# A change to a kernel

A Trainium2 kernel in raw Bass. Each change is traced through the code before it is run; then its result is given, and at the end why.

## The inputs

From the reference program:

~~~python
kernel_name = 'mk_dlrm_tower_d1_rec_r8_28bdd8'
~~~

The reference program's inputs, by name, type and shape:

~~~text
r_dense_t: float32 [512, 256]
ids: int32 [512, 26]
tbl_0: float32 [1250, 64]
tbl_1: float32 [12500, 64]
tbl_2: float32 [12500, 64]
tbl_3: float32 [1250, 64]
tbl_4: float32 [12500, 64]
tbl_5: float32 [1250, 64]
tbl_6: float32 [1250, 64]
tbl_7: float32 [1000, 64]
tbl_8: float32 [1250, 64]
tbl_9: float32 [1250, 64]
tbl_10: float32 [1000, 64]
tbl_11: float32 [1250, 64]
tbl_12: float32 [1250, 64]
tbl_13: float32 [1000, 64]
tbl_14: float32 [1000, 64]
tbl_15: float32 [125000, 64]
tbl_16: float32 [125000, 64]
tbl_17: float32 [1000, 64]
tbl_18: float32 [12500, 64]
tbl_19: float32 [1250, 64]
tbl_20: float32 [1250, 64]
tbl_21: float32 [1000, 64]
tbl_22: float32 [125000, 64]
tbl_23: float32 [12500, 64]
tbl_24: float32 [12500, 64]
tbl_25: float32 [1000, 64]
W_top1: float32 [768, 512]
b_top1: float32 [512]
W_top2: float32 [512, 256]
b_top2: float32 [256]
W_top3: float32 [256, 1]
L0_rec_Wd: float32 [128, 256]
L0_rec_gd: float32 [128]
L0_rec_bd: float32 [128]
L0_rec_Ws: float32 [128, 64]
L0_rec_gs: float32 [128]
L0_rec_bs: float32 [128]
L0_rec_Wsi: float32 [32, 26]
L0_rec_gsi: float32 [32]
L0_rec_bsi: float32 [32]
L0_rec_Wl: float32 [512, 528]
L0_rec_gl: float32 [512]
L0_rec_bl: float32 [512]
~~~

## The kernel

This version passes the check below. Parts that the changes do not touch are left out, as marked.

~~~python
from contextlib import ExitStack
import numpy as np
import concourse.bass as bass
from concourse import mybir
ALU = mybir.AluOpType
ACT = mybir.ActivationFunctionType
AX_X = mybir.AxisListType.X
F32 = mybir.dt.float32
BF16 = mybir.dt.bfloat16
I32 = mybir.dt.int32
P = 128
EPS = 1e-5
B = 512
NF = 26
D = 64
E = 128
PR = 32
DENSE = 256
OUT = 512
KEPT = 384
H1 = 512
H2 = 256
GROUP = 128
NG = B // GROUP
TILES = GROUP * NF // P
PAIRS = TILES // 2
HALF = TILES // 2
QS = 16
QUARTERS = GROUP // QS
BLOCKS = QUARTERS // 2
QUAD = 4 * D
ITEMS = 2 * PR + 3
SLOTS = QS // 4
NB = GROUP // 4
KC = PR // 8
ROW_ONE, ROW_S, ROW_XS = 32, 64, 96
ROWS_X = ROW_XS + 1
def span(k):
    return P * k // NF, (P * k + P - 1) // NF
SPANS = [span(k)[1] - span(k)[0] + 1 for k in range(HALF)]
AT = [sum(SPANS[:k]) for k in range(HALF)]
NSPAN = sum(SPANS)
def pieces(k):
    lo, hi = span(k)
    out = []
    for c in range(BLOCKS):
        a, b = max(lo, QS * c), min(hi, QS * c + QS - 1)
        if a <= b:
            out.append((c, (a - QS * c) * PR, (b - a + 1) * PR, (AT[k] + a - lo) * PR))
    return out
LAST_PAIR = [(QS * NF * (c + 1) - 1) // P for c in range(BLOCKS)]
FIRST_PAIR = [QS * NF * c // P for c in range(BLOCKS)]
STEPS = NG * PAIRS
QUADS = STEPS // 2
QUADS_AHEAD = 3
TICKS = 4
START, END = -24, 150
def pairs_at(tick, lag, n=STEPS):
    k, rest = divmod(tick - lag, TICKS)
    return [k] if rest == 0 and 0 <= k < n else []
def quads_at(tick, lag):
    return [k // 2 for k in pairs_at(tick, lag) if k % 2 == 0]
def blocks_at(tick, lag):
    return [BLOCKS * (k // PAIRS) + c for k in pairs_at(tick, lag) for c in range(BLOCKS) if LAST_PAIR[c] == k % PAIRS]
def groups_at(tick, lag, n=NG):
    return [g for g in range(n) if TICKS * PAIRS * (g + 1) + lag == tick]
def gram_entry(p, k):
    i, c = p % PR, KC * (p // PR) + k
    return None if i == c else (i, c) if i > c else (PR - 1 - i, PR - 1 - c)
STACKING = 16 * 4 * 4
ACT_PARTS = [(1, 1), (1, 2), (1, 3), (3, 2), (3, 3)]
POOL_PARTS = [(2, 0), (2, 1), (2, 2), (2, 3)]
DVE_PARTS = [(a, r) for a in range(4) for r in range(4) if (a, r) not in ACT_PARTS + POOL_PARTS]
EARLY = NB // 2
NTU, NPC = 2, 2
def wait_if_any(eng, semaphore, value):
    if value > 0:
        eng.wait_ge(semaphore, value)
def dlrm_tower(nc, t):
    ctx = ExitStack()
    with ctx:
        def sb(name, shape, dt=F32):
            return ctx.enter_context(nc.sbuf_tensor(name, shape, dt))
        def pb(name, shape):
            return ctx.enter_context(nc.psum_tensor(name, shape, F32))
        def sem(name):
            return ctx.enter_context(nc.semaphore(name))
# ... lines 88 to 94 left out
        u_ms = sb("u_ms", [P, 2, 4])
        u_sd = sb("u_sd", [P, 2, 4])
        u_r = sb("u_r", [P, 2, 4])
        cs = sb("cs", [P, 2, QS, PR])
        ysq = sb("ysq", [P, 2, QS, PR])
        y_ms = sb("y_ms", [P, 2, 2, QS])
        y_sd = sb("y_sd", [P, 2, 2, QS])
        y_r = sb("y_r", [P, 2, 2, QS])
        T = sb("T", [P, GROUP // 2, ITEMS])
        gram = sb("gram", [P, 2, ITEMS, NB])
        z = [sb(f"z{i}", [P, 2, 4, KC, NB]) for i in range(2)]
        zm = [sb(f"zm{i}", [P, KC, 4, NB]) for i in range(2)]
        zx = [sb(f"zx{i}", [P, 4, NB]) for i in range(2)]
        f_bn = sb("f_bn", [P, 6])
        f_mv = sb("f_mv", [P, 2])
        f_sd = sb("f_sd", [P, 1])
        f_r = sb("f_r", [P, 1])
        znorm = sb("znorm", [P, KEPT])
        zT = sb("zT", [P, KEPT // P, GROUP])
        dense1 = sb("dense1", [P, H1 // P, (NG - 1) * GROUP])
        h1 = sb("h1", [P, H1 // P, GROUP])
        h2 = sb("h2", [P, H2 // P, GROUP])
        y_row = sb("y_row", [1, B])
        wbd = sb("wbd", [P, NSPAN, PR])
        proj_w = sb("proj_w", [P, P + E])
        ident = proj_w[:, 0:P]
        wsT = proj_w[:, P:]
        wc = sb("wc", [P, P])
        mbd = sb("mbd", [P, P])
        wg = sb("wg", [P, E])
        comb_w = sb("comb_w", [P, HALF * PR + NSPAN + E + 2])
        wsi_rows = comb_w[:, 0:HALF * PR].rearrange("p (k c) -> p k c", c=PR)
        in_span = comb_w[:, HALF * PR:HALF * PR + NSPAN]
        gs_b = comb_w[:, HALF * PR + NSPAN:HALF * PR + NSPAN + E]
        gdbd = comb_w[:, HALF * PR + NSPAN + E:]
        wsi_m = sb("wsi_m", [P, HALF])
        ws_m = sb("ws_m", [P, 1])
        bias9 = sb("bias9", [P, E + PR])
        sel9 = sb("sel9", [P, 3, E + PR])
        part = sb("part", [P, 3, E + PR], BF16)
        rest = sb("rest", [P, 2, E + PR])
        chosen = sb("chosen", [P, 3, E + PR])
        acc9 = sb("acc9", [P, E + PR])
        bias_l = sb("bias_l", [P, E], BF16)
        bias_r = sb("bias_r", [P, QS, PR], BF16)
        wdT = sb("wdT", [P, DENSE // P, E])
        wd_m = sb("wd_m", [P, DENSE // P])
        denseT = sb("denseT", [P, DENSE // P, B])
        xsq = sb("xsq", [P, NG, E])
        x_ms = sb("x_ms", [P, NG])
        x_sd = sb("x_sd", [P, NG])
        x_r = sb("x_r", [P, NG])
        x_rows = sb("x_rows", [P, NG, E])
        xT = sb("xT", [P, B])
        xs = sb("xs", [P, NG, 4, NB])
        wl = sb("wl", [P, KC, OUT])
        wlx = sb("wlx", [PR, OUT])
        wl5 = sb("wl5", [P, OUT])
        gb = sb("gb", [P, 4, KC])
        gg = sb("gg", [P, 4, KC])
        sel = sb("sel", [P, 2, KC, PR])
        fold = sb("fold", [P, KC, ROWS_X])
        fold_b = sb("fold_b", [P, KC, PR])
        foldx = sb("foldx", [PR, ROWS_X])
        gbsi = sb("gbsi", [PR, 2])
        mask = sb("mask", [P, KC], I32)
        glbl = sb("glbl", [P, 2, KEPT // P])
        w1 = sb("w1", [P, (KEPT + DENSE) // P, H1])
        b1 = sb("b1", [P, H1 // P])
        w2 = sb("w2", [P, H1 // P, H2])
        b2 = sb("b2", [P, H2 // P])
        w3 = sb("w3", [P, H2 // P])
        ones = sb("ones", [P, P])
        eps = sb("eps", [P, 1])
        warm = sb("warm", [P, 1])
        TU = [pb(f"tu{i}", [P, 512]) for i in range(NTU)]
        PC = [pb(f"pc{i}", [P, QS, PR]) for i in range(NPC)]
        PY = [pb(f"py{i}", [P, QS, PR]) for i in range(2)]
        PZ = pb("pz", [P, 512])
        PZv = PZ[:, 0:SLOTS * ITEMS].rearrange("p (b c) -> p c b", c=ITEMS)
        PF = pb("pf", [P, 512])
        l_ids = sem("l_ids")
        l_proj = sem("l_proj")
        l_comb = sem("l_comb")
        l_nine = sem("l_nine")
        l_dense = sem("l_dense")
        l_late = sem("l_late")
        rows_ready = sem("rows_ready")
        gathered = [sem(f"gathered{pair}") for pair in range(STEPS)]
        consts_ready = sem("consts_ready")
        t_done = sem("t_done")
        wc_done = sem("wc_done")
        m_done = sem("m_done")
        v_done = sem("v_done")
        c_done = sem("c_done")
        y_done = sem("y_done")
        z_done = sem("z_done")
        f_done = sem("f_done")
        tz_done = sem("tz_done")
        m1_done = sem("m1_done")
        m2_done = sem("m2_done")
        m3_done = sem("m3_done")
        x_done = sem("x_done")
        sc_done = sem("sc_done")
        sc_ready = sem("sc_ready")
        xs_done = sem("xs_done")
        xt_done = sem("xt_done")
        w5_done = sem("w5_done")
        d1_done = sem("d1_done")
        embT_ready = sem("embT_ready")
        wc_ready = sem("wc_ready")
        mbd_ready = sem("mbd_ready")
        u_sd_ready = sem("u_sd_ready")
        cs_ready = sem("cs_ready")
        ysq_ready = sem("ysq_ready")
        y_sd_ready = sem("y_sd_ready")
        xcol_ready = sem("xcol_ready")
        gram_ready = sem("gram_ready")
        f_sd_ready = sem("f_sd_ready")
        zT_ready = sem("zT_ready")
        h1_ready = sem("h1_ready")
        h2_ready = sem("h2_ready")
        y_ready = sem("y_ready")
        x_ms_ready = sem("x_ms_ready")
        xT_ready = sem("xT_ready")
        x_sd_ready = sem("x_sd_ready")
        xs_ready = sem("xs_ready")
        zx_xs_ready = sem("zx_xs_ready")
        wl5_ready = sem("wl5_ready")
        d1_ready = sem("d1_ready")
        dve_setup = sem("dve_setup")
        wsT_ready = sem("wsT_ready")
        wbd_ready = sem("wbd_ready")
        wsi_ready = sem("wsi_ready")
        wd_ready = sem("wd_ready")
        bias_ready = sem("bias_ready")
        x_r_ready = sem("x_r_ready")
        x_rows_ready = sem("x_rows_ready")
        wl_ready = sem("wl_ready")
        fold_ready = sem("fold_ready")
        wg_ready = sem("wg_ready")
        multiplied = sem("multiplied")
        u_sum_ready = sem("u_sum_ready")
        u_ms_ready = sem("u_ms_ready")
        u_r_ready = sem("u_r_ready")
        scaled = sem("scaled")
        y_ms_ready = sem("y_ms_ready")
        y_r_ready = sem("y_r_ready")
        T_ready = sem("T_ready")
        f_bn_ready = sem("f_bn_ready")
        f_mv_ready = sem("f_mv_ready")
        f_r_ready = sem("f_r_ready")
        znorm_ready = sem("znorm_ready")
        h1_sum_ready = sem("h1_sum_ready")
        stacked = [sem(f"stacked{i}") for i in range(2)]
        late_stacked = sem("late_stacked")
        linear_ready = sem("linear_ready")
        turned = sem("turned")
        merged = sem("merged")
        stored = sem("stored")
        def f_bank(g):
            return PF if g < NG - 1 else PY[0][:, :, :].rearrange("p b c -> p (b c)")
        def folded(g, a, r, columns):
            at = PR * (a % 2) + KC * r
            of = gram[PR * a:PR * a + PR, g % 2, at:at + KC, columns]
            row, k, column = of.ap
            return bass.AP(of.tensor, of.offset, [row, (NB * (PR - KC - 2 * KC * r), 2), k, column])
        def layer1(g, m):
            return PF[:, P * m:P * m + P] if g < NG - 1 else [*TU, *(c[:, :, :].rearrange("p b c -> p (b c)") for c in PC)][m][:, 0:P]
        def layer2(g, m):
            return PF[:, P * m:P * m + P] if g < NG - 1 else [PF, PZ][m][:, 0:P]
        def layer3(g):
            return PF[0:1, 0:GROUP] if g < NG - 1 else TU[0][0:1, 0:GROUP]
        block = ctx.enter_context(nc.Block())
        @block.sync
        def _(sp):
            sp.dma_start(index_parts[:, :], t["index_parts"]).then_inc(l_ids, 16)
            sp.dma_start(proj_w[:, :], t["proj_w"]).then_inc(l_proj, 16)
            sp.dma_start(bias9[:, 0:E], t["bs"].partition_broadcast(P)).then_inc(l_nine, 16)
            sp.dma_start(sel9[:, :, :], t["sel9"]).then_inc(l_nine, 16)
            sp.wait_ge(gathered[5], 32)
            for dst, src in ((wl, "wl"), (wlx, "wlx"), (gb, "gb"), (sel, "sel"), (gbsi, "gbsi"), (mask, "mask"),
                             (glbl, "glbl"), (w1, "w1"), (b1, "b1"), (w2, "w2"), (b2, "b2"), (w3, "w3")):
                sp.dma_start(dst[tuple(slice(None) for _ in dst.shape)], t[src]).then_inc(l_late, 16)
            def stack(g, samples):
                sp.wait_ge(gram_ready, g * QUARTERS + samples.stop // SLOTS)
                wait_if_any(sp, f_done, g - 1)
                for a in range(4):
                    for r in range(4):
                        sp.dma_start(z[g % 2][PR * r:PR * r + PR, :, a, :, samples], folded(g, a, r, samples)).then_inc(stacked[g % 2], 16)
            for g in range(NG - 1):
                stack(g, slice(0, NB))
            sp.wait_ge(y_ready, NG)
            sp.dma_start(t["out"].rearrange("b one -> one b"), y_row[:, :]).then_inc(stored, 16)
            sp.wait_ge(stored, 16)
        @block.gpsimd
        def _(pool):
            pool.memset(eps[:, :], EPS).then_inc(consts_ready, 1)
            pool.memset(ones[:, :], 1.0).then_inc(consts_ready, 1)
            pool.memset(mbd[:, :], 0.0).then_inc(consts_ready, 1)
            pool.wait_ge(l_ids, 16)
            def gather(pairs):
                for pair in pairs:
                    g, j = divmod(pair, PAIRS)
                    if pair % 2 == 0:
                        wait_if_any(pool, t_done, pair // 2 + 1 - QUADS_AHEAD)
                    for half in range(2):
                        pool.indirect_dma_start(
                            emb[:, 2 * pair + half, :], None, t["tables"],
                            bass.IndirectOffsetOnAxis(ap=rows_at[:, 2 * g + half, j:j + 1], axis=0),
                        ).then_inc(gathered[pair], 16)
            pool.tensor_tensor(rows_at[:, :, :], ids.rearrange("p (h k) -> p h k", k=HALF),
                               bases.unsqueeze(1).to_broadcast([P, NG * TILES // HALF, HALF]),
                               ALU.add).then_inc(rows_ready, 1)
            pool.wait_ge(rows_ready, 1)
            gather(range(6))
            pool.memset(T[:, :, ITEMS - 1:ITEMS], 1.0).then_inc(consts_ready, 1)
            pool.memset(fold[:, :, :], 0.0).then_inc(consts_ready, 1)
            pool.memset(foldx[:, :], 0.0).then_inc(consts_ready, 1)
            for i in range(2):
                pool.memset(zx[i][:, :, :], 0.0).then_inc(consts_ready, 1)
            pool.wait_ge(consts_ready, 8)
            for i in range(2):
                pool.memset(zx[i][ROW_ONE:ROW_ONE + 1, :, :], 1.0).then_inc(consts_ready, 1)
            gather(range(6, STEPS))
            last = NG - 1
            pool.wait_ge(gram_ready, NG * QUARTERS - QUARTERS // 2)
            pool.wait_ge(f_done, last - 1)
            for a in range(4):
                for r in range(4):
                    pool.tensor_copy(z[last % 2][PR * r:PR * r + PR, :, a, :, 0:EARLY], folded(last, a, r, slice(0, EARLY)))
            pool.wait_ge(gram_ready, NG * QUARTERS)
            for a, r in POOL_PARTS:
                i = pool.tensor_copy(z[last % 2][PR * r:PR * r + PR, :, a, :, EARLY:], folded(last, a, r, slice(EARLY, NB)))
            i.then_inc(late_stacked, 1)
        @block.tensor
        def _(pe):
            def transposes(i):
                for half in range(2):
                    pe.wait_ge(gathered[2 * i + half], 32)
                    if half == 0:
                        wait_if_any(pe, multiplied, i + 1 - NTU)
                    if half == 0 and i == 0:
                        pe.wait_ge(l_proj, 16)
                    if half == 0 and i == 1:
                        pe.wait_ge(mbd_ready, 1)
                    mm = pe.transpose(TU[i % NTU][:, P * half:P * half + P],
                                      emb[:, 4 * i + 2 * half:4 * i + 2 * half + 2, :].rearrange("p t d -> p (t d)"), ident)
                mm.then_inc(t_done, 1)
            def spread_products(i):
                pe.wait_ge(embT_ready, i + 1)
                if i == 0:
                    pe.wait_ge(mbd_ready, 1)
                for half in range(2):
                    mm = pe.matmul(TU[i % NTU][:, QUAD + P * half:QUAD + P * half + P],
                                   embT[:, i % 2, P * half:P * half + P], mbd[:, :], start=True, stop=True)
                mm.then_inc(v_done, 1)
            def combine(step):
                g, j = divmod(step, PAIRS)
                pe.wait_ge(scaled, (g * PAIRS + j) // 2 + 1)
                if g == 0:
                    pe.wait_ge(wbd_ready, j + 1)
                of = emb[:, 2 * (g * PAIRS + j):2 * (g * PAIRS + j) + 2, :].rearrange("p t d -> p (t d)")
                for c, col, n, at in pieces(j):
                    m = BLOCKS * g + c
                    first = j == FIRST_PAIR[c]
                    if first:
                        wait_if_any(pe, cs_ready, m + 1 - NPC)
                    mm = pe.matmul(PC[m % NPC][:, :, :].rearrange("p b c -> p (b c)")[:, col:col + n], of,
                                   wbd[:, :, :].rearrange("p b c -> p (b c)")[:, at:at + n],
                                   start=first, stop=col + n == QS * PR, skip_group_check=True)
                    if j == LAST_PAIR[c]:
                        mm.then_inc(c_done, 1)
            def project(m):
                pe.wait_ge(cs_ready, m + 1)
                wait_if_any(pe, T_ready, 2 * m)
                if m == 0:
                    pe.wait_ge(bias_ready, 1)
                    pe.wait_ge(wg_ready, 1)
                for half in range(2):
                    at = slice(D * half, D * half + D)
                    pe.matmul(PY[half][:, :, :].rearrange("p b c -> p (b c)"), bias_l[at, :],
                              bias_r[at, :, :].rearrange("p b c -> p (b c)"),
                              start=True, stop=False, skip_group_check=True)
                for half in range(2):
                    at = slice(D * half, D * half + D)
                    mm = pe.matmul(PY[half][:, :, :].rearrange("p b c -> p (b c)"), wg[at, :],
                                   cs[at, m % 2, :, :].rearrange("p b c -> p (b c)"),
                                   start=False, stop=True, skip_group_check=True)
                mm.then_inc(y_done, 1)
            def gram_products(m, half):
                pe.wait_ge(T_ready, 2 * m + half + 1)
                if m % BLOCKS == 0 and half == 0:
                    pe.wait_ge(xcol_ready, m // BLOCKS + 1)
                wait_if_any(pe, gram_ready, 2 * m + half)
                at = QS // 2 * (2 * (m % BLOCKS) + half)
                for b in range(SLOTS):
                    for h in range(2):
                        of = T[:, at + 2 * b + h, :]
                        mm = pe.matmul(PZ[2 * PR * h:2 * PR * h + 2 * PR, ITEMS * b:ITEMS * (b + 1)],
                                       of[:, 0:2 * PR], of, start=True, stop=True)
                mm.then_inc(z_done, 1)
            def flat_layer(g, k):
                if k == 0:
                    pe.wait_ge(merged, g + 1)
                    pe.wait_ge(zx_xs_ready, g + 1)
                    if g < NG - 1:
                        wait_if_any(pe, y_ready, g)
                    if g == 0:
                        pe.wait_ge(d1_ready, H1 // P)
                        pe.wait_ge(wl5_ready, 1)
                        pe.wait_ge(wl_ready, KC)
                if k < KC:
                    pe.matmul(f_bank(g)[:, :], zm[g % 2][:, k, :, :].rearrange("p a b -> p (a b)"), wl[:, k, :],
                              start=(k == 0), stop=False)
                else:
                    pe.wait_ge(linear_ready, g + 1)
                    pe.matmul(f_bank(g)[:, :], zx[g % 2][0:ROWS_X, :, :].rearrange("p a b -> p (a b)"), wl5[0:ROWS_X, :],
                              start=False, stop=True).then_inc(f_done, 1)
            def z_transposes(g):
                pe.wait_ge(znorm_ready, g + 1)
                for c in range(KEPT // P):
                    mm = pe.transpose(f_bank(g)[:, P * c:P * c + P], znorm[:, P * c:P * c + P], ident)
                mm.then_inc(tz_done, 1)
            def dense_layer(m):
                if m == 0:
                    pe.wait_ge(l_late, 16 * 12)
                    pe.wait_ge(wl5_ready, 1)
                wait_if_any(pe, d1_ready, m)
                for c in range(DENSE // P):
                    mm = pe.matmul(PF[:, 0:(NG - 1) * GROUP], w1[:, 3 + c, P * m:P * m + P], denseT[:, c, 0:(NG - 1) * GROUP],
                                   start=(c == 0), stop=(c == DENSE // P - 1))
                mm.then_inc(d1_done, 1)
            def mlp1(g, m):
                pe.wait_ge(zT_ready, g + 1)
                for c in range(3):
                    mm = pe.matmul(layer1(g, m), w1[:, c, P * m:P * m + P], zT[:, c, :], start=(c == 0), stop=(c == 2))
                if m == H1 // P - 1:
                    mm.then_inc(m1_done, 1)
            def mlp1_dense(g, m):
                for c in (3, 4):
                    pe.matmul(layer1(g, m), w1[:, c, P * m:P * m + P], denseT[:, c - 3, GROUP * g:GROUP * (g + 1)],
                              start=(c == 3), stop=False)
            def mlp1_rest(g, m):
                pe.wait_ge(zT_ready, g + 1)
                for c in range(3):
                    mm = pe.matmul(layer1(g, m), w1[:, c, P * m:P * m + P], zT[:, c, :], start=False, stop=(c == 2))
                mm.then_inc(m1_done, 1)
            def mlp2(g):
                if g < NG - 1:
                    pe.wait_ge(h1_ready, g + 1)
                    for m in range(H2 // P):
                        for c in range(H1 // P):
                            mm = pe.matmul(layer2(g, m), w2[:, c, P * m:P * m + P], h1[:, c, :],
                                           start=(c == 0), stop=(c == H1 // P - 1))
                else:
                    pe.wait_ge(y_ready, g)
                    for c in range(H1 // P):
                        pe.wait_ge(h1_ready, g + c + 1)
                        for m in range(H2 // P):
                            mm = pe.matmul(layer2(g, m), w2[:, c, P * m:P * m + P], h1[:, c, :],
                                           start=(c == 0), stop=(c == H1 // P - 1))
                mm.then_inc(m2_done, 1)
            def mlp3(g):
                pe.wait_ge(h2_ready, g + 1)
                for c in range(H2 // P):
                    mm = pe.matmul(layer3(g), w3[:, c:c + 1], h2[:, c, :],
                                   start=(c == 0), stop=(c == H2 // P - 1))
                mm.then_inc(m3_done, 1)
            def bias_sums():
                pe.wait_ge(consts_ready, 2)
                pe.wait_ge(wsi_ready, 1)
                pe.matmul(PZ[:, 0:PR], ones[0:NF, :], wsi_rows[0:NF, 0, :], start=True, stop=True).then_inc(sc_done, 1)
            def spread_matrix():
                pe.wait_ge(l_proj, 16)
                pe.wait_ge(wsT_ready, 1)
                pe.transpose(TU[1][:, 0:P], wsT, ident).then_inc(wc_done, 1)
                pe.wait_ge(wc_ready, 1)
                pe.matmul(TU[1][:, P:2 * P], wc[:, :], wc[:, :], start=True, stop=True).then_inc(m_done, 1)
            def x_projected():
                pe.wait_ge(wd_ready, 1)
                pe.wait_ge(l_dense, 32)
                for g in range(NG):
                    for c in range(DENSE // P):
                        mm = pe.matmul(PF[:, E * g:E * g + E], denseT[:, c, GROUP * g:GROUP * (g + 1)], wdT[:, c, :],
                                       start=(c == 0), stop=(c == DENSE // P - 1))
                mm.then_inc(x_done, 1)
            def x_transposes():
                pe.wait_ge(x_rows_ready, 1)
                for g in range(NG):
                    mm = pe.transpose(PF[:, GROUP * g:GROUP * (g + 1)], x_rows[:, g, :], ident)
                mm.then_inc(xt_done, 1)
            def x_sums():
                pe.wait_ge(xT_ready, 1)
                pe.matmul(PF[0:1, :], ones[:, 0:1], xT[:, :], start=True, stop=True).then_inc(xs_done, 1)
            def folded_weights():
                pe.wait_ge(fold_ready, 1)
                pe.wait_ge(xs_ready, 1)
                for k in range(KC):
                    pe.matmul(PF[0:ROWS_X, :], fold[:, k, :], wl[:, k, :], start=(k == 0), stop=False)
                pe.matmul(PF[0:ROWS_X, :], foldx[:, :], wlx[:, :], start=False, stop=True).then_inc(w5_done, 1)
            for tick in range(START, END):
                for g in groups_at(tick, 41, NG - 2):
                    flat_layer(g, 1)
                for g in groups_at(tick, 88, NG - 2):
                    mlp3(g)
                for m in blocks_at(tick, 2):
                    project(m)
                for g in groups_at(tick, 48, NG - 2):
                    flat_layer(g, 3)
                for g in groups_at(tick, 57, NG - 2):
                    z_transposes(g)
                for g in groups_at(tick, 48, NG - 2):
                    flat_layer(g, 4)
                for m in pairs_at(tick, 45, H1 // P):
                    dense_layer(m)
                for step in pairs_at(tick, -2):
                    combine(step)
                for g in groups_at(tick, 66, NG - 2):
                    mlp1(g, 1)
                for g in groups_at(tick, 84, NG - 2):
                    mlp2(g)
                if tick == -2:
                    x_transposes()
                for g in groups_at(tick, 68, NG - 2):
# ... lines 520 to 548 left out
            flat_layer(last - 2, 3)
            combine(STEPS - 14)
            flat_layer(last - 2, 4)
            gram_products(end - 5, 0)
# ... lines 553 to 555 left out
            transposes(QUADS - 4)
            combine(STEPS - 13)
            gram_products(end - 5, 1)
            combine(STEPS - 12)
            mlp1(last - 2, 0)
            mlp1(last - 2, 1)
            mlp1(last - 2, 2)
            combine(STEPS - 11)
            mlp1(last - 2, 3)
            gram_products(end - 4, 0)
            spread_products(QUADS - 4)
            transposes(QUADS - 3)
            combine(STEPS - 10)
            gram_products(end - 4, 1)
            spread_products(QUADS - 3)
            combine(STEPS - 9)
            project(end - 3)
            mlp2(last - 2)
            transposes(QUADS - 2)
            combine(STEPS - 8)
            combine(STEPS - 7)
            spread_products(QUADS - 2)
            combine(STEPS - 6)
            combine(STEPS - 5)
            project(end - 2)
            transposes(QUADS - 1)
            gram_products(end - 3, 0)
            combine(STEPS - 4)
            combine(STEPS - 3)
            mlp3(last - 2)
            gram_products(end - 3, 1)
# ... lines 587 to 592 left out
            flat_layer(last - 1, 2)
            combine(STEPS - 2)
            combine(STEPS - 1)
            flat_layer(last - 1, 3)
            flat_layer(last - 1, 4)
# ... lines 598 to 626 left out
        def _(act):
# ... lines 628 to 630 left out
            def spread_matrix():
                act.wait_ge(wc_done, 1)
                act.activation(wc[:, :], TU[1][:, 0:P], ACT.Copy, scale=float(E) ** -0.5).then_inc(wc_ready, 1)
                act.wait_ge(m_done, 1)
                act.wait_ge(consts_ready, 3)
                act.activation(mbd[0:D, 0:D], TU[1][0:D, P:P + D], ACT.Copy)
                act.activation(mbd[D:P, D:P], TU[1][D:P, P + D:2 * P], ACT.Copy).then_inc(mbd_ready, 1)
            def embT_copy(i):
                act.wait_ge(t_done, i + 1)
                act.activation(embT[:, i % 2, :], TU[i % NTU][:, 0:QUAD], ACT.Copy).then_inc(embT_ready, 1)
            def u_spread(i):
                act.wait_ge(u_ms_ready, i + 1)
                act.activation(u_sd[:, i % 2, :], u_ms[:, i % 2, :], ACT.Sqrt).then_inc(u_sd_ready, 1)
            def c_copy(m):
                act.wait_ge(c_done, m + 1)
                wait_if_any(act, y_done, m - 1)
                act.activation(cs[:, m % 2, :, :], PC[m % NPC][:, :, :], ACT.Copy).then_inc(cs_ready, 1)
            def y_square(m):
                act.wait_ge(y_done, m + 1)
                for half in range(2):
                    act.activation(ysq[:, half, :, :], PY[half][:, :, :], ACT.Square,
                                   scale=float(PR) ** -0.5).then_inc(ysq_ready, 1)
            def y_spread(m):
                act.wait_ge(y_ms_ready, 2 * m + 2)
                act.activation(y_sd[:, m % 2, :, :], y_ms[:, m % 2, :, :], ACT.Sqrt, bias=eps[:, :]).then_inc(y_sd_ready, 1)
            def gram_copy(m, half):
                g, q = m // BLOCKS, 2 * (m % BLOCKS) + half
                act.wait_ge(z_done, 2 * m + half + 1)
                wait_if_any(act, stacked[g % 2], STACKING * (g // 2))
                act.activation(gram[:, g % 2, :, SLOTS * q:SLOTS * (q + 1)], PZv,
                               ACT.Copy).then_inc(gram_ready, 1)
            def x_columns(g):
                wait_if_any(act, z_done, g * QUARTERS)
                act.activation(T[:, :, 2 * PR:2 * PR + 2].rearrange("p (b h) s -> p b h s", h=2),
                               xT[:, GROUP * g:GROUP * (g + 1)].rearrange("p (h s b) -> p b h s", h=2, s=2), ACT.Copy).then_inc(xcol_ready, 1)
            def x_sums_copy(g):
                act.wait_ge(consts_ready, 10)
                act.wait_ge(xs_ready, 1)
                wait_if_any(act, f_done, g - 1)
                act.activation(zx[g % 2][ROW_XS:ROW_XS + 1, :, :].rearrange("p a b -> p (a b)"),
                               xs[ROW_XS:ROW_XS + 1, g, :, :].rearrange("p a b -> p (a b)"),
                               ACT.Copy).then_inc(zx_xs_ready, 1)
            def f_spread(g):
                act.wait_ge(f_mv_ready, g + 1)
                act.activation(f_sd[:, :], f_mv[:, 1:2], ACT.Sqrt, bias=eps[:, :]).then_inc(f_sd_ready, 1)
            def z_scaled(g):
                act.wait_ge(l_late, 16 * 12)
                act.wait_ge(tz_done, g + 1)
                for c in range(KEPT // P):
                    a = act.activation(zT[:, c, :], f_bank(g)[:, P * c:P * c + P], ACT.Identity, scale=glbl[:, 0, c:c + 1], bias=glbl[:, 1, c:c + 1])
                a.then_inc(zT_ready, 1)
            def dense_copy(m):
                if m == 0:
                    act.wait_ge(l_late, 16 * 12)
                act.wait_ge(d1_done, m + 1)
                act.activation(dense1[:, m, :], PF[:, 0:(NG - 1) * GROUP], ACT.Identity, bias=b1[:, m:m + 1]).then_inc(d1_ready, 1)
            def h1_relu(g):
                if g < NG - 1:
                    act.wait_ge(h1_sum_ready, g + 1)
                    act.activation(h1[:, :, :], h1[:, :, :], ACT.Relu).then_inc(h1_ready, 1)
                else:
                    for m in range(H1 // P):
                        act.wait_ge(m1_done, g + m + 1)
                        act.activation(h1[:, m, :], layer1(g, m), ACT.Relu, bias=b1[:, m:m + 1]).then_inc(h1_ready, 1)
            def scale_wl(k):
                act.wait_ge(w5_done, 1)
                act.wait_ge(fold_ready, 1)
                act.activation(wl[:, k, :], wl[:, k, :], ACT.Copy, scale=gg[:, 0, k:k + 1]).then_inc(wl_ready, 1)
            def h2_relu(g):
                act.wait_ge(m2_done, g + 1)
                for m in range(H2 // P):
                    a = act.activation(h2[:, m, :], layer2(g, m), ACT.Relu, bias=b2[:, m:m + 1])
                a.then_inc(h2_ready, 1)
            def y_copy(g):
                act.wait_ge(m3_done, g + 1)
                act.activation(y_row[0:1, GROUP * g:GROUP * (g + 1)], layer3(g),
                               ACT.Copy).then_inc(y_ready, 1)
            def xs_copy():
                act.wait_ge(xs_done, 1)
                act.activation(xs[ROW_XS:ROW_XS + 1, :, :, :].rearrange("p g a b -> p (g a b)"), PF[0:1, :],
                               ACT.Copy).then_inc(xs_ready, 1)
            def wl5_copy():
                act.wait_ge(w5_done, 1)
                act.activation(wl5[0:ROWS_X, :], PF[0:ROWS_X, :], ACT.Copy).then_inc(wl5_ready, 1)
            def late_stack(g, samples):
                act.wait_ge(gram_ready, QUARTERS * (g + 1))
                for a, r in ACT_PARTS:
                    i = act.activation(z[g % 2][PR * r:PR * r + PR, :, a, :, samples], folded(g, a, r, samples), ACT.Copy)
                i.then_inc(late_stacked, 1)
            def x_spread():
                act.wait_ge(x_done, 1)
                for g in range(NG):
                    a = act.activation(xsq[:, g, :], PF[:, E * g:E * g + E], ACT.Square, scale=float(E) ** -0.5,
                                       accum_out=x_ms[:, g:g + 1])
                a.then_inc(x_ms_ready, 1)
                act.wait_ge(x_ms_ready, 1)
                act.activation(x_sd[:, :], x_ms[:, :], ACT.Sqrt, bias=eps[:, :]).then_inc(x_sd_ready, 1)
            def x_scaled():
                act.wait_ge(l_comb, 16)
                act.wait_ge(xt_done, 1)
                act.activation(xT[:, :], PF[:, :], ACT.Identity, scale=gdbd[:, 0:1],
                               bias=gdbd[:, 1:2]).then_inc(xT_ready, 1)
            act.wait_ge(consts_ready, 2)
            act.activation(warm[:, :], eps[:, :], ACT.Sqrt)
            for tick in range(START, END):
# ... lines 736 to 832 left out
        def _(dve):
            steps = [0]
            def chain(ins):
                steps[0] += 1
                ins.then_inc(dve_setup, 1)
                dve.wait_ge(dve_setup, steps[0])
# ... lines 839 to 852 left out
            def place(k):
                if k == 0:
                    dve.wait_ge(wsi_ready, 1)
                n = SPANS[k]
                dve.tensor_tensor(wbd[:, AT[k]:AT[k] + n, :], wsi_rows[:, k, :].unsqueeze(1).to_broadcast([P, n, PR]),
                                  in_span[:, AT[k]:AT[k] + n].unsqueeze(2).to_broadcast([P, n, PR]),
                                  ALU.mult).then_inc(wbd_ready, 1)
            def x_normalised():
                dve.wait_ge(x_sd_ready, 1)
                dve.reciprocal(x_r[:, :], x_sd[:, :]).then_inc(x_r_ready, 1)
                dve.wait_ge(x_r_ready, 1)
                dve.tensor_tensor(x_rows[:, :, :], PF[:, :].rearrange("p (g e) -> p g e", e=E),
                                  x_r[:, :].unsqueeze(2).to_broadcast([P, NG, E]), ALU.mult).then_inc(x_rows_ready, 1)
            def fold_weights():
                dve.wait_ge(l_late, 16 * 12)
                dve.wait_ge(consts_ready, 10)
                ga, gB, ba, bB = (gb[:, i, :] for i in range(4))
                chain(dve.tensor_tensor(gg[:, 0, :], ga, gB, ALU.mult))
# ... lines 871 to 873 left out
                chain(dve.tensor_tensor(fold_b[:, :, :], sel[:, 1, :, :],
                                        gg[:, 2, :].unsqueeze(2).to_broadcast([P, KC, PR]), ALU.mult))
                to = fold[:, :, ROW_S:ROW_S + PR]
                chain(dve.tensor_tensor(to, sel[:, 0, :, :], gg[:, 1, :].unsqueeze(2).to_broadcast([P, KC, PR]), ALU.mult))
                chain(dve.tensor_tensor(to, to, fold_b[:, :, :], ALU.add))
                chain(dve.tensor_scalar(fold[:, :, ROW_ONE:ROW_ONE + 1], gg[:, 3, :].unsqueeze(2), float(E), None,
                                        ALU.mult))
                chain(dve.tensor_scalar(foldx[:, 0:PR], ident[0:PR, 0:PR], gbsi[:, 0:1], None, ALU.mult))
                dve.tensor_copy(foldx[:, ROW_XS:ROW_XS + 1], gbsi[:, 1:2]).then_inc(fold_ready, 1)
            def first_layer_sums(g):
                dve.wait_ge(m1_done, g + 1)
                dve.wait_ge(d1_ready, H1 // P)
                wait_if_any(dve, m2_done, g)
                dve.tensor_tensor(h1[:, :, :], PF[:, :].rearrange("p (m b) -> p m b", b=GROUP),
                                  dense1[:, :, GROUP * g:GROUP * (g + 1)], ALU.add).then_inc(h1_sum_ready, 1)
            def centre_ws():
                dve.wait_ge(l_proj, 16)
                chain(dve.tensor_reduce(ws_m[:, :], wsT, AX_X, ALU.add))
                chain(dve.tensor_scalar(ws_m[:, :], ws_m[:, :], -1.0 / E, None, ALU.mult))
                dve.tensor_tensor(wsT, wsT, ws_m[:, :].to_broadcast([P, E]), ALU.add).then_inc(wsT_ready, 1)
            def centre_wsi():
                dve.wait_ge(l_comb, 16)
                chain(dve.tensor_reduce(wsi_m[:, :], wsi_rows, AX_X, ALU.add))
                chain(dve.tensor_scalar(wsi_m[:, :], wsi_m[:, :], -1.0 / PR, None, ALU.mult))
                dve.tensor_tensor(wsi_rows, wsi_rows, wsi_m[:, :].unsqueeze(2).to_broadcast([P, HALF, PR]),
                                  ALU.add).then_inc(wsi_ready, 1)
            def centre_wd():
                dve.wait_ge(l_dense, 32)
                chain(dve.tensor_reduce(wd_m[:, :], wdT[:, :, :], AX_X, ALU.add))
                chain(dve.tensor_scalar(wd_m[:, :], wd_m[:, :], -1.0 / E, None, ALU.mult))
                dve.tensor_tensor(wdT[:, :, :], wdT[:, :, :], wd_m[:, :].unsqueeze(2).to_broadcast([P, DENSE // P, E]),
                                  ALU.add).then_inc(wd_ready, 1)
            def gamma_weights():
                dve.wait_ge(wsT_ready, 1)
                dve.wait_ge(l_comb, 16)
                dve.tensor_tensor(wg[:, :], wsT, gs_b, ALU.mult).then_inc(wg_ready, 1)
            def u_sums(i):
                dve.wait_ge(v_done, i + 1)
                dve.tensor_tensor(prod[:, i % 2, :], TU[i % NTU][:, QUAD:2 * QUAD],
                                  emb[:, 4 * i:4 * i + 4, :].rearrange("p t d -> p (t d)"), ALU.mult).then_inc(multiplied, 1)
                dve.wait_ge(multiplied, i + 1)
                dve.tensor_reduce(u_sum[:, i % 2, :], prod[:, i % 2, :].rearrange("p (t d) -> p t d", d=D), AX_X,
                                  ALU.add).then_inc(u_sum_ready, 1)
                dve.wait_ge(u_sum_ready, i + 1)
                dve.tensor_scalar(u_ms[:, i % 2, :], u_sum[:, i % 2, :], 0.0, EPS, ALU.max, ALU.add).then_inc(u_ms_ready, 1)
            def scale_rows(i):
                dve.wait_ge(u_sd_ready, i + 1)
                dve.reciprocal(u_r[:, i % 2, :], u_sd[:, i % 2, :]).then_inc(u_r_ready, 1)
                dve.wait_ge(u_r_ready, i + 1)
                rows = emb[:, 4 * i:4 * i + 4, :]
                dve.tensor_tensor(rows, rows, u_r[:, i % 2, :].unsqueeze(2).to_broadcast([P, 4, D]),
                                  ALU.mult).then_inc(scaled, 1)
            def y_sums(m):
                for half in range(2):
                    dve.wait_ge(ysq_ready, 2 * m + half + 1)
                    dve.tensor_reduce(y_ms[:, m % 2, half, :], ysq[:, half, :, :], AX_X, ALU.add).then_inc(y_ms_ready, 1)
            def normalise(m):
                dve.wait_ge(y_sd_ready, m + 1)
                dve.reciprocal(y_r[:, m % 2, :, :], y_sd[:, m % 2, :, :]).then_inc(y_r_ready, 1)
                dve.wait_ge(y_r_ready, m + 1)
                at = QS * (m % BLOCKS)
                for half in range(2):
                    to = T[:, at + QS // 2 * half:at + QS // 2 * (half + 1), 0:2 * PR].rearrange("p b (s c) -> p b s c", s=2)
                    dve.tensor_tensor(to, PY[half][:, :, :].rearrange("p (b s) c -> p b s c", s=2),
                                      y_r[:, m % 2, half, :].rearrange("p (b s) -> p b s", s=2).unsqueeze(3)
                                      .to_broadcast([P, QS // 2, 2, PR]), ALU.mult).then_inc(T_ready, 1)
            def merge(g):
                if g < NG - 1:
                    dve.wait_ge(stacked[g % 2], STACKING * (g // 2 + 1))
                else:
                    dve.wait_ge(late_stacked, 3)
                dve.stream_shuffle(zm[g % 2][:, ::-1, :, :].rearrange("p k a b -> p a k b"), z[g % 2][:, 1, :, :, :],
                                   [PR - 1 - i for i in range(PR)]).then_inc(turned, 1)
                dve.wait_ge(turned, g + 1)
                dve.copy_predicated(zm[g % 2][:, :, :, :], mask[:, :].unsqueeze(2).unsqueeze(3).to_broadcast([P, KC, 4, NB]),
                                    z[g % 2][:, 0, :, :, :].rearrange("p a k b -> p k a b")).then_inc(merged, 1)
            def late_stack(g, samples):
                dve.wait_ge(gram_ready, QUARTERS * (g + 1))
                for a, r in DVE_PARTS:
                    i = dve.tensor_copy(z[g % 2][PR * r:PR * r + PR, :, a, :, samples], folded(g, a, r, samples))
                i.then_inc(late_stacked, 1)
            def z_stats(g):
                dve.wait_ge(f_done, g + 1)
                dve.bn_stats(f_bn[:, :], f_bank(g)[:, :]).then_inc(f_bn_ready, 1)
                dve.wait_ge(f_bn_ready, g + 1)
                dve.bn_aggr(f_mv[:, :], f_bn[:, :]).then_inc(f_mv_ready, 1)
            def z_normalised(g):
                dve.wait_ge(f_sd_ready, g + 1)
                dve.reciprocal(f_r[:, :], f_sd[:, :]).then_inc(f_r_ready, 1)
                dve.wait_ge(f_r_ready, g + 1)
                dve.tensor_scalar(znorm[:, :], f_bank(g)[:, 0:KEPT], f_mv[:, 0:1], f_r[:, :],
                                  ALU.subtract, ALU.mult).then_inc(znorm_ready, 1)
            def linear_features(g, a):
                if a == 0:
                    dve.wait_ge(gram_ready, (g + 1) * QUARTERS)
                    wait_if_any(dve, f_done, g - 1)
                of = gram[PR * a:PR * a + PR, g % 2, :, :]
                dve.tensor_copy(zx[g % 2][0:PR, a, :], of[:, 2 * PR + a % 2, :])
                i = dve.tensor_copy(zx[g % 2][ROW_S:ROW_S + PR, a, :], of[:, ITEMS - 1, :])
                if a == 3:
                    i.then_inc(linear_ready, 1)
# ... lines 975 to 1054 left out
def layouts(inputs):
# ... lines 1056 to 1072 left out
    out["comb_w"] = np.concatenate([wsi_rows.reshape(P, HALF * PR), in_span, np.tile(a["L0_rec_gs"], (P, 1)),
# ... lines 1074 to 1106 left out
def kernel(**inputs):
    import concourse.bacc as bacc
    from concourse.bass_utils import run_bass_kernel_spmd
    nc = bacc.Bacc("TRN2", target_bir_lowering=False, num_devices=1)
    arrays = {f"{k}_dram": v for k, v in layouts(inputs).items()}
    t = {k[:-5]: nc.dram_tensor(k, v.shape, mybir.dt.from_np(v.dtype), kind="ExternalInput").ap()
         for k, v in arrays.items()}
    t["out"] = nc.dram_tensor("y_dram", (B, 1), F32, kind="ExternalOutput").ap()
    dlrm_tower(nc, t)
    r = run_bass_kernel_spmd(nc, [arrays], core_ids=[0])
    return r.results[0]["y_dram"]
~~~

## The check

Each version is built for the chip and then run in the instruction-level simulator with its race detector on. The run must end, and the outputs must be finite and agree with the reference within bounds. A version can fail by a data race, a semaphore race, a deadlock, NaN or inf, wrong values, a read of memory that it has not written, or a refusal by the build. The simulator fills memory that was never written with NaN and refuses most reads of bytes that still belong to an earlier tile.

## Change 1, to the kernel above

~~~diff
--- before.py
+++ after.py
@@ -292,6 +292,15 @@
             pool.memset(eps[:, :], EPS).then_inc(consts_ready, 1)
             pool.memset(ones[:, :], 1.0).then_inc(consts_ready, 1)
             pool.memset(mbd[:, :], 0.0).then_inc(consts_ready, 1)
+            pool.memset(T[:, :, ITEMS - 1:ITEMS], 1.0).then_inc(consts_ready, 1)
+            pool.memset(fold[:, :, :], 0.0).then_inc(consts_ready, 1)
+            pool.memset(foldx[:, :], 0.0).then_inc(consts_ready, 1)
+            for i in range(2):
+                pool.memset(zx[i][:, :, :], 0.0).then_inc(consts_ready, 1)
+            pool.wait_ge(consts_ready, 8)
+            for i in range(2):
+                pool.memset(zx[i][ROW_ONE:ROW_ONE + 1, :, :], 1.0).then_inc(consts_ready, 1)
+            pool.wait_ge(consts_ready, 10)
             pool.wait_ge(l_ids, 16)
             def gather(pairs):
                 for pair in pairs:
@@ -307,16 +316,7 @@
                                bases.unsqueeze(1).to_broadcast([P, NG * TILES // HALF, HALF]),
                                ALU.add).then_inc(rows_ready, 1)
             pool.wait_ge(rows_ready, 1)
-            gather(range(6))
-            pool.memset(T[:, :, ITEMS - 1:ITEMS], 1.0).then_inc(consts_ready, 1)
-            pool.memset(fold[:, :, :], 0.0).then_inc(consts_ready, 1)
-            pool.memset(foldx[:, :], 0.0).then_inc(consts_ready, 1)
-            for i in range(2):
-                pool.memset(zx[i][:, :, :], 0.0).then_inc(consts_ready, 1)
-            pool.wait_ge(consts_ready, 8)
-            for i in range(2):
-                pool.memset(zx[i][ROW_ONE:ROW_ONE + 1, :, :], 1.0).then_inc(consts_ready, 1)
-            gather(range(6, STEPS))
+            gather(range(STEPS))
             last = NG - 1
             pool.wait_ge(gram_ready, NG * QUARTERS - QUARTERS // 2)
             pool.wait_ge(f_done, last - 1)
~~~

### Trace

1. The diff, hunk by hunk.
- Hunk 1: the seven Pool memsets (`T[:, :, ITEMS - 1:ITEMS]`, `fold`, `foldx`, `zx[0]`, `zx[1]`, row 32 of each `zx`) and `pool.wait_ge(consts_ready, 8)` move ahead of `pool.wait_ge(l_ids, 16)`. A new `pool.wait_ge(consts_ready, 10)` follows. It touches `consts_ready`; no shapes change.
- Hunk 2: `gather(range(6))`, the memsets and `gather(range(6, STEPS))` become `gather(range(STEPS))`. It touches `emb`, `rows_at`, `gathered[...]`, `t_done`.

2. Counts on `consts_ready`. Increments in program order: `eps` 1, `ones` 2, `mbd` 3, `T` 4, `fold` 5, `foldx` 6, `zx[0]` 7, `zx[1]` 8, then the wait for 8, then the two rows give 9 and 10. The total is 10 and the sequence is as before. Can Pool's new wait for 10 stall? Both increments it needs are issued before it and depend on no other engine, so it is met.

3. Write after write on `zx`. Row `ROW_ONE` = 32 is zeroed, then set to 1.0. `pool.wait_ge(consts_ready, 8)` still stands between them. Only eight increments exist before that wait, so 8 means both zero fills completed.

4. Intermediate waits. The printed waiters are `pe.wait_ge(consts_ready, 2)` in `bias_sums` (reads `ones`), `act.wait_ge(consts_ready, 2)` before `warm` (reads `eps`), `act.wait_ge(consts_ready, 3)` in `spread_matrix` (overwrites `mbd`), and waits for 10 in `x_sums_copy` and `fold_weights`. Previously `pool.wait_ge(l_ids, 16)` and `pool.wait_ge(rows_ready, 1)` lay between increments 3 and 4. Now the `T` memset follows the `mbd` memset directly. Can the value 3 be made by `eps`, `ones` and `T` while `mbd` is unfinished? The Trainium skill, "GPSIMD Engine Reference", warns that consecutive Pool instructions are no barrier between cores. A core starts the next instruction once its own share is done, while an instruction completes only when all eight cores are done. The Trainium skill, "TensorE: Matmul & The Clock Gate", states that GPSIMD is strict FIFO per Q7 core. Memsets 1 to 8 cover all 128 partitions, except `foldx` (32 partitions), where idle cores still send a dummy request. Every core therefore finishes its share of `mbd` before its share of `T`, and the all-core completion of `T` cannot precede that of `mbd`. The value 3 still means `mbd` is zeroed, and 2 still means `eps` and `ones`. All increments come from one engine, so no second producer can meet a wait.

5. The cross-core warning itself. Does a Pool instruction read what a neighbouring Pool instruction wrote? The memsets read nothing and write distinct tensors, apart from step 3. The next compute instruction, `pool.tensor_tensor(rows_at...)`, reads `ids` and `bases` behind `l_ids` 16; their declarations are in the lines left out. The gathers read `rows_at` behind `pool.wait_ge(rows_ready, 1)`, which stays.

6. The gather loop. `TILES` = 26, `PAIRS` = 13, `STEPS` = 52, `QUADS` = 26. For even `pair` the wait is `t_done >= pair // 2 + 1 - 3`.
- Pairs 0, 2, 4 give −2, −1, 0, so no wait.
- Pair 6 gives 1, pair 26 gives 11, pair 50 gives 23.
- `transposes(i)` needs `gathered[2i]` and `gathered[2i+1]` at 32. `t_done` 1 needs pairs 0 and 1; `t_done` 23 needs pairs up to 45. All are issued earlier.

The sequence of gathers and waits is the same as that of the two old calls joined. Each pair keeps its own semaphore with two increments of 16. `emb` slots `2 * pair + half` run 0 to 103 as before.

7. Waits lost with the removed block. Only `pool.wait_ge(consts_ready, 8)` stood there, and it moved with the memsets. Were the memsets protected by their late position? They followed `l_ids`, `rows_ready` and the issue of six pairs, none of which concerns `T`, `fold`, `foldx` or `zx`. The writers on other engines come later. `fold_weights` and `x_sums_copy` wait for 10. `normalise`, `x_columns`, `gram_products` and `linear_features` carry no such wait. For them the memsets now complete before any gather is issued, because of `pool.wait_ge(consts_ready, 10)`. `gram_products` waits on `T_ready`, which descends through `y_done`, `c_done`, `scaled`, `v_done` and `t_done` from `gathered`. Its read of column 66 of `T` is thus ordered after the fill.

8. Deadlock. Increments 4 to 10 now arrive earlier and depend on nothing. Pairs 0 to 5 are delayed only by the memsets, and `sp.wait_ge(gathered[5], 32)` is still met. `bias_parts`, part of `fold_weights` and the tick loops are left out; any wait there on `consts_ready` meets the same ten increments in the same sequence.

9. Weighing. No operand, shape or allocation is new, and one wait is added. The riskiest access is ScalarE's `act.activation(mbd[0:D, 0:D], ...)` over Pool's zero fill, now that increment 4 follows increment 3 with no wait between. `act.wait_ge(consts_ready, 3)` closes it, given the per-core order of step 4. The remaining risk is a detector that treats the unseparated increments as interchangeable. The version is expected to pass.

Verdict before the run: it passes the check (chance of passing: 88 in 100).

### Result

The version passed the check. It also gave the right result on a Trainium2 chip.

## Why change 1 passed

A near version failed with a data race:

~~~text
RaceCondition: Serialization hazard (Pool instruction with Q7 core 0 writing SBUF partitions 32-47 then Pool instruction with Q7 core 2 writing SBUF partitions 32-47): the earlier instruction is Pool instruction #14 and engine Pool is only synchronized with Pool instructions through #12 when the current instruction issues; two Q7 cores both reading, or both writing, the same 16 SBUF partitions at the same time can corrupt data and hang the Pool engine (seen on trn2 hardware). Make the Pool engine wait for the earlier instruction's completion before it issues the current one.
Earlier instruction:
[cut]
~~~

From that version to this one:

~~~diff
--- before.py
+++ after.py
@@ -301,4 +301,5 @@
             for i in range(2):
                 pool.memset(zx[i][ROW_ONE:ROW_ONE + 1, :, :], 1.0).then_inc(consts_ready, 1)
+            pool.wait_ge(consts_ready, 10)
             pool.wait_ge(l_ids, 16)
             def gather(pairs):
~~~

The weak spot is the new neighbour of the two `pool.memset(zx[i][ROW_ONE:ROW_ONE + 1, :, :], 1.0)`. The rule comes from the message: two Q7 cores must not both write the same 16 partitions at once, even in different tensors.

Cores are counted from the operand's start partition. A memset starting at partition 32 therefore uses core 0 there. The next Pool compute instruction, `pool.tensor_tensor(rows_at[:, :, :], ...)`, has 128 partitions and writes 32-47 with core 2.

The printed message does not name the pair. #14 is likely the `zx[1]` row memset and #12 the last zero fill, covered by `pool.wait_ge(consts_ready, 8)`; the two lie two instructions apart. `pool.wait_ge(l_ids, 16)` counts a DMA and says nothing about these memsets. `pool.wait_ge(consts_ready, 10)` holds Pool until both row memsets complete, and it is the only line the near version lacks.

In the original kernel `rows_at` was written before these memsets. The next Pool compute instruction, a `tensor_copy`, stood behind `pool.wait_ge(f_done, last - 1)`, which descends through `zx_xs_ready` from `act.wait_ge(consts_ready, 10)`.

The hazard is real on trn2. The near version on a chip: not run.

The trace in hindsight. The forecast was right, but it missed the real risk. Step 5 tested Pool neighbours only for reads and shared tensors, not for two cores writing partitions 32-47. Step 2 checked the new wait for 10 only for a stall, and step 7 credited it only for other engines. Step 9 ranked the `mbd` copy riskiest instead of the `rows_at` write. That ranking was wrong. Step 7 also implied that the memsets gained nothing from their late position, yet that position kept the `rows_at` write ahead of the row memsets. No other step states anything that the printed code shows false. Steps 2, 4 and 6 carried the forecast, and their counts hold. The pass settles step 9's doubt: the detector accepted the unseparated increments. Step 8 rested on left-out lines (part of `fold_weights`, parts of the tick loops, and a `bias_parts` that the printed code never names); step 5 left `ids` and `bases` unseen.

To carry over. When Pool compute instructions are moved, compare the start partitions of each new pair, neighbours or not, that has no wait or explicit drain covering the earlier one between them.
